# A change to a kernel

A Trainium2 kernel in raw Bass. Each change is traced through the code before it is run; then its result is given, and at the end why.

## The inputs

From the reference program:

~~~python
kernel_name = 'mk_seq_preln_d4_jaxref_r8_d32b67'
~~~

The reference program's inputs, by name, type and shape:

~~~text
L0_attn_hidden_states: float32 [2, 1024, 128]
L0_attn_w_attn: float32 [128, 384]
L0_attn_b_attn: float32 [384]
L0_attn_w_proj: float32 [128, 128]
L0_attn_b_proj: float32 [128]
L0_ffn_w_gate: int32 [384, 128]
L0_ffn_w_up: int32 [384, 128]
L0_ffn_w_down: int32 [128, 384]
L1_attn_Wq: float32 [128, 128]
L1_attn_bq: float32 [128]
L1_attn_Wk: float32 [128, 128]
L1_attn_bk: float32 [128]
L1_attn_Wv: float32 [128, 128]
L1_attn_bv: float32 [128]
L1_ffn_base_W: float32 [128, 128]
L1_ffn_base_b: float32 [128]
L1_ffn_shared_A: float32 [16, 128]
L1_ffn_shared_B: float32 [128, 16]
L1_ffn_routed_A: float32 [6, 16, 128]
L1_ffn_routed_B: float32 [6, 128, 16]
L1_ffn_router_W: float32 [6, 128]
L1_ffn_router_b: float32 [6]
L2_attn_Wq: float32 [128, 128]
L2_attn_bq: float32 [128]
L2_attn_Wk: float32 [128, 128]
L2_attn_bk: float32 [128]
L2_attn_Wv: float32 [128, 128]
L2_attn_bv: float32 [128]
L2_attn_Wo: float32 [128, 128]
L2_attn_bo: float32 [128]
L2_ffn_gate_w: float32 [128, 8]
L2_ffn_w1: float32 [8, 128, 256]
L2_ffn_b1: float32 [8, 256]
L2_ffn_w2: float32 [8, 256, 128]
L2_ffn_b2: float32 [8, 128]
L2_ffn_ln_g: float32 [8, 128]
L2_ffn_ln_b: float32 [8, 128]
L3_attn_W_qkv: float32 [128, 3072]
L3_attn_RF: float32 [16, 64, 64]
L3_attn_W_out: float32 [1024, 128]
L3_attn_b_out: float32 [128]
L3_ffn_gate_w: float32 [8, 128]
L3_ffn_w1: float32 [8, 512, 128]
L3_ffn_w2: float32 [8, 128, 512]
L3_ffn_w3: float32 [8, 512, 128]
~~~

## The kernel

This version passes the check below. Parts that the changes do not touch are left out, as marked.

~~~python
import collections
import itertools
from contextlib import ExitStack
import numpy as np
import concourse.bass as bass
from concourse import mybir
F32 = mybir.dt.float32
BF16 = mybir.dt.bfloat16
F32R = mybir.dt.float32r
I32 = mybir.dt.int32
ALU = mybir.AluOpType
ACT = mybir.ActivationFunctionType
AX = mybir.AxisListType
P = 128
B, S, D = 2, 1024, 128
T = B * S
NT = T // P
CH = 512
NC = T // CH
TPC = CH // P
LN_EPS = 1e-5
class Part:
    def __init__(self, ready, tensor=None, vector=None, scalar=None, gpsimd=None, sync=None,
                 before_norm=None, bias=None, early=True):
        self.ready, self.before_norm, self.bias, self.early = ready, before_norm or {}, bias, early
        self.tensor, self.vector, self.scalar, self.gpsimd, self.sync = tensor, vector, scalar, gpsimd, sync
class Norm:
    def __init__(self, nc, m, k, before, biased, counted):
# ... lines 29 to 34 stand in the diff
        return NC * self.k + c + 1
    def biased_value(self, c):
        return NC * self.biased + c + 1
    def split_xnT(self):
        self.split = tuple(self.m.rounded.take(name, [P, T], F32R) for name in ("x_high", "x_low"))
        self.m.splits += 1
        return self.split
    def split_value(self, c):
        return NC * self.splits_before + c + 1
# ... lines 44 to 46 left out
        return self.m.loaded[area], 16 * self.m.loads[area]
    def done(self, c):
# ... lines 49 to 61 stand in the diff
        self.counted_stats += 1
        dve.wait_ge(*self.before.ready[c])
        for t in range(c * TPC, (c + 1) * TPC):
            last = nc.vector.bn_stats(m.stats[:, t, :], m.x[:, t, :])
        last.then_inc(m.ln_var, 1)
        dve.wait_ge(m.ln_var, 2 * self.value(c) - 1)
# ... lines 68 to 80 stand in the diff
        if self.k == 0:
            pool.wait_ge(m.set_up, 2)
        for c in range(NC):
# ... lines 84 to 97 stand in the diff
        nc, m = self.nc, self.m
        if c == 0 and self.k == 0:
            pool.wait_ge(m.consts_in, 16 * (2 + len(BIASES)))
# ... lines 101 to 115 stand in the diff
            for j in range(TPC):
                last = nc.tensor.transpose(m.ps[:, self.banks[n % len(self.banks)], j * P:(j + 1) * P], m.xn[:, n * TPC + j, :], m.ident[:, :])
# ... lines 118 to 129 stand in the diff
                act.wait_ge(m.ln_xnT, self.value(n))
                nc.scalar.activation(self.split[0][:, n * CH:(n + 1) * CH], m.xnT[:, n * CH:(n + 1) * CH], ACT.Copy).then_inc(m.x_high_set, 1)
            self.copied += 1
def l0_attn(nc, m, A, sem, sb, norm):
    H, HD, PAD, GH = 16, 8, 32, 4
    G = H // GH
    UNITS = B * G
    TB = S // P
# ... lines 138 to 156 left out
    before = sb("l0a_before", [P, CH + P], BF16)
# ... lines 158 to 172 left out
    o = m.xn
    oT = numT[:, 0, :]
# ... lines 175 to 180 stand in the diff
    stack_in = [sem(f"l0a_stack_in{n}") for n in range(BUFS)]
    mrows_in = [sem(f"l0a_mrows_in{n}") for n in range(BUFS)]
# ... lines 183 to 187 left out
    x_done = m.x_done
# ... lines 189 to 194 left out
    def probs(g):
        i = g % RING
        return m.xnT[:, :].rearrange("p (h n) -> p h n", h=GH) if i == 0 else ring[:, i - 1, :, :]
# ... lines 198 to 262 left out
    BANK, FREED, EXPS = {}, {}, {}
# ... lines 264 to 521 left out
    def vector(dve, after):
# ... lines 523 to 575 left out
        def divide(u, qc):
# ... lines 577 to 579 left out
            turned = m.ps[:, BANK["turn_num", u, qc], :].rearrange("p (t h e) -> p t h e", h=GH, e=PAD)
# ... lines 581 to 584 left out
            nc.vector.tensor_tensor(o[:, t0:t0 + TPC, g * GH * HD:(g + 1) * GH * HD].rearrange("p t (h e) -> p t h e", e=HD),
                                    turned[:, :, :, 0:HD], r.unsqueeze(3).broadcast_to([P, TPC, GH, HD]), ALU.mult).then_inc(o_set, 1)
# ... lines 587 to 590 left out
        for c in range(NC):
# ... lines 592 to 594 left out
            nc.vector.tensor_tensor(xs, m.ps[:, c, :].rearrange("p (j d) -> p j d", d=D), xs, ALU.add).then_inc(x_done, 1)
# ... lines 596 to 603 left out
    return Part([(x_done, norm.done(c)) for c in range(NC)], tensor=tensor, vector=vector, scalar=scalar, gpsimd=gpsimd, sync=sync,
                before_norm={"gpsimd": set_ones}, bias="L0_attn_b_proj")
def l0_ffn(nc, m, A, sem, sb, norm):
    F = 384
    FT = F // P
# ... lines 609 to 616 left out
    w_in, w_all = norm.loads(1)
    w_set = sem("l0f_w_set")
    up_done = sem("l0f_up_done")
    sg_done, h_done = sem("l0f_sg_done"), sem("l0f_h_done")
    down_done, x_done = sem("l0f_down_done"), m.x_done
    def sync(sp):
        sp.dma_start(wi[:, :, :], A["L0_ffn_w"]).then_inc(w_in, 16)
    def widen(act):
        act.wait_ge(w_in, w_all)
        nc.scalar.activation(w_up[:, :, :], wi[:, 0:2, :], ACT.Copy).then_inc(w_set, 1)
        nc.scalar.activation(w_down[:, :], wi[:, 2, :], ACT.Copy, scale=SCALE * SCALE).then_inc(w_set, 1)
    def tensor(pe):
        def gates(c):
            norm.wait_xnT(pe, c)
            cs = slice(c * CH, (c + 1) * CH)
            for f in range(FT):
                s = c * FT + f
                if s >= 2:
                    pe.wait_ge(h_done, s - 1)
                for half in range(2):
                    out, lhsT = m.ps[:, 2 * (s % 2) + half, :], w_up[:, half, f * P:(f + 1) * P]
                    nc.tensor.matmul(out, lhsT, x_high[:, cs], start=True, stop=False)
                    nc.tensor.matmul(out, lhsT, x_low[:, cs], start=False, stop=True).then_inc(up_done, 1)
        def down(c):
            if c >= 2:
                pe.wait_ge(x_done, norm.done(c - 2))
            for f in range(FT):
                pe.wait_ge(h_done, c * FT + f + 1)
                for j in range(TPC):
                    mm = nc.tensor.matmul(m.ps[:, 4 + c % 2, j * P:(j + 1) * P], hT[:, c % 2, f, j * P:(j + 1) * P],
                                          w_down[:, f * P:(f + 1) * P], start=(f == 0 and j == 0), stop=(f == FT - 1), skip_group_check=True)
# ... lines 648 to 654 left out
    def scalar(act):
        for s in range(NC * FT):
            norm.copy_xnT(act, s // FT + 1)
            act.wait_ge(up_done, 2 * s + 1)
            nc.scalar.activation(sg[:, s % 2, :], m.ps[:, 2 * (s % 2), :], ACT.Silu, scale=SCALE).then_inc(sg_done, 1)
    def vector(dve, after):
        def add(c):
# ... lines 662 to 677 stand in the diff
    H, HD = 16, 8
    HB = NT // 2
# ... lines 680 to 684 left out
    bcol = sb("l1a_bcol", [P, 2])
    bwide = sb("l1a_bwide", [P, 2, P])
    bias = sb("l1a_bias", [P, 5, D])
# ... lines 688 to 693 left out
    w_in, w_all = norm.loads(8)
# ... lines 695 to 697 left out
    step, exps, x_done = sem("l1a_step"), sem("l1a_exps"), sem("l1a_x_done")
    ORDER = [t for half in range(2) for pos in range(2) for t in range(pos * HB + half * TPC, pos * HB + half * TPC + TPC)]
    def sync(sp):
# ... lines 701 to 703 left out
        sp.dma_start(w[:, 4, :], A["L1_attn_wkvT"][:, 1, :]).then_inc(w_in, 16)
        sp.dma_start(bcol[:, :], A["L1_attn_bcol"]).then_inc(w_in, 16)
# ... lines 706 to 716 stand in the diff
        for j in range(2):
            nc.tensor.matmul(m.ps[:, 0, j * P:(j + 1) * P], wqk[:, j, :], rope[:, :], start=True, stop=True)
# ... lines 719 to 724 stand in the diff
    def tensor(pe):
        pe.wait_ge(rot_set, 1)
        for n, t in enumerate(ORDER):
# ... lines 728 to 732 left out
            nc.tensor.matmul(m.ps[:, n % 4, 0:width], m.xnT[:, t * P:(t + 1) * P], cols, start=True, stop=True).then_inc(mm_done, 1)
    def scalar(act):
        norm.copy_xnT(act, NC - 1)
        for half in range(2):
            act.wait_ge(step, STEPS * half + 4)
            nc.scalar.activation(ex[:, :, :], sc[:, :, :], ACT.Exp, scale=SCALE).then_inc(exps, 1)
    STEPS = 11
    def vector(dve, after):
        count = [0]
        def then(ins):
            ins.then_inc(step, 1)
            count[0] += 1
            dve.wait_ge(step, count[0])
        for n, t in enumerate(ORDER):
            dve.wait_ge(mm_done, n + 1)
            dst, k, b0 = (kv0[:, t, :, :], 2, 0) if t < HB else (qkv1[:, t - HB, :, :], 3, 2)
            nc.vector.tensor_tensor(dst, m.ps[:, n % 4, 0:k * D].rearrange("p (a d) -> p a d", d=D), bias[:, b0:b0 + k, :],
                                    ALU.add).then_inc(taken, 1)
        for half in range(2):
# ... lines 752 to 762 left out
            then(nc.vector.tensor_tensor(sc[:, :, :], sc[:, :, :], mx[:, :].unsqueeze(1).broadcast_to([P, 2, TPC * H]), ALU.subtract))
            x0 = m.x[:, hs, :]
            x1 = m.x[:, HB + half * TPC:HB + (half + 1) * TPC, :]
            nc.vector.scalar_tensor_tensor(out=x0, in0=v0, scalar=0.5, in1=x0, op0=ALU.mult, op1=ALU.add).then_inc(x_done, 1)
            after(dve, half)
# ... lines 768 to 772 left out
            split = lambda a: a.rearrange("p t (h e) -> p t h e", e=HD)
            part = lambda j: prod[:, j, :].rearrange("p (t h e) -> p t h e", h=H, e=HD)
            then(nc.vector.tensor_tensor(part(0), split(v0), weight(0), ALU.mult))
            then(nc.vector.tensor_tensor(part(1), split(v1), weight(1), ALU.mult))
            then(nc.vector.tensor_tensor(prod[:, 0, :], prod[:, 0, :], prod[:, 1, :], ALU.add))
            then(nc.vector.tensor_tensor(x1, x1, tile(prod[:, 0, :]), ALU.add))
            assert count[0] == STEPS * (half + 1)
# ... lines 780 to 786 stand in the diff
    HID = (E + 1) * R
    W = HID + E
# ... lines 789 to 793 left out
    e_, sel_, wte = (sb(f"l1f_{n}", [P, NT, EP]) for n in ("e", "sel", "wte"))
    z, tot, f1 = (sb(f"l1f_{n}", [P, NT]) for n in ("z", "tot", "f1"))
# ... lines 796 to 801 stand in the diff
    y_mm, x_done = sem("l1f_y_mm"), m.x_done
    def sync(sp):
# ... lines 804 to 806 left out
    def tensor(pe):
        pe.wait_ge(w_in, w_all)
        for c in range(NC):
            norm.wait_xnT(pe, c)
            for j in range(TPC):
                t = c * TPC + j
                mm = nc.tensor.matmul(m.ps[:, c, j * W:(j + 1) * W], m.xnT[:, t * P:(t + 1) * P], wa[:, :], start=True, stop=True)
            mm.then_inc(h_mm, 1)
        norm.wait_xnT(pe, NC - 1)
        for c in range(NC + 1):
            if c < NC:
# ... lines 818 to 822 left out
                mm.then_inc(turned, 1)
            if c:
                b = c - 1
                pe.wait_ge(hT_set, b + 1)
                if b >= 2:
                    pe.wait_ge(x_done, norm.done(b - 2))
                for j in range(TPC):
                    t = b * TPC + j
                    y = m.ps[:, 6 + b % 2, j * P:(j + 1) * P]
                    nc.tensor.matmul(y, m.xnT[:, t * P:(t + 1) * P], base[:, :], start=(j == 0), stop=False, skip_group_check=True)
                    mm = nc.tensor.matmul(y, hT[:, b % 2, j * P:(j + 1) * P], wb[:, :], start=False, stop=True, skip_group_check=True)
                mm.then_inc(y_mm, 1)
    def scalar(act):
# ... lines 836 to 838 left out
        for c in range(NC):
            act.wait_ge(turned, c + 1)
            if c >= 2:
                act.wait_ge(y_mm, c - 1)
            nc.scalar.activation(hT[:, c % 2, :], m.ps[0:HID, 4 + c % 2, :], ACT.Copy).then_inc(hT_set, 1)
    STEP_D = 3 + RANK_STEPS
    def vector(dve, after):
        count = [0]
        def then(ins):
            ins.then_inc(step, 1)
            count[0] += 1
            dve.wait_ge(step, count[0])
        L = r.logits
        then(nc.vector.memset(L[:, :, E:EP], -3e38))
        dve.wait_ge(w_in, w_all)
        hview = lambda c: m.ps[:, c, 0:TPC * W].rearrange("p (j w) -> p j w", w=W)
        for c in range(NC):
            dve.wait_ge(h_mm, c + 1)
            ts = slice(c * TPC, (c + 1) * TPC)
            nc.vector.tensor_copy(h[:, ts, E * R:HID], hview(c)[:, :, E * R:HID])
            ins = nc.vector.tensor_tensor(L[:, ts, 0:E], hview(c)[:, :, HID:W], rb[:, :].unsqueeze(1).broadcast_to([P, TPC, E]), ALU.add)
# ... lines 860 to 875 left out
        for c in range(NC):
            ts = slice(c * TPC, (c + 1) * TPC)
            for j in range(TPC):
                t = c * TPC + j
                ins = nc.vector.tensor_tensor(h[:, t, 0:E * R].rearrange("p (e r) -> p e r", r=R),
# ... lines 881 to 890 left out
def l2_attn(nc, m, A, sem, sb, norm):
    H, HD = 16, 8
    G = H // 4
    PAD = 32
    TB = S // P
# ... lines 896 to 903 left out
    early = sb("l2a_early", [P, NT * D])
# ... lines 905 to 916 left out
    norm.bias_late = True
    w_in, w_all = norm.loads(6)
# ... lines 919 to 924 left out
    x_done = m.x_done
# ... lines 926 to 1053 left out
    def vector(dve, after):
# ... lines 1055 to 1062 left out
        for n in range(2 * NC):
            if n + 1 < 2 * NC:
                lower(n + 1)
            if n % 2:
# ... lines 1067 to 1069 left out
                ts = slice(c * TPC, (c + 1) * TPC)
# ... lines 1071 to 1090 left out
        def divide(t):
            dve.wait_ge(n_turned, t + 1)
            turned = m.ps[:, 5, :].rearrange("p (h e) -> p h e", e=PAD)
            nc.vector.tensor_scalar(den[:, t % 2, :], turned[:, :, HD], 1e-6, None, ALU.add).then_inc(den_set, 1)
# ... lines 1095 to 1099 left out
        def add(c):
# ... lines 1101 to 1103 left out
            nc.vector.tensor_tensor(xs, m.ps[:, 6, :].rearrange("p (j d) -> p j d", d=D), xs, ALU.add).then_inc(x_done, 1)
# ... lines 1105 to 1115 left out
    return Part([(x_done, norm.done(c)) for c in range(NC)], tensor=tensor, vector=vector, scalar=scalar, gpsimd=gpsimd, sync=sync,
                before_norm={"gpsimd": clear}, bias="L2_attn_bo", early=False)
def l2_ffn(nc, m, A, sem, sb, norm):
    E, F = 8, 256
    FT = F // P
    W1, W2, B1 = 0, F, 2 * F
    EPS = 1e-6
    STEPS = E * NC
# ... lines 1124 to 1126 left out
    w1_high, w1_low = (m.rounded.take(f"l2f_w1_{n}", [P, 2, F], F32R) for n in ("high", "low"))
# ... lines 1128 to 1130 left out
    gate = sb("l2f_gate", [P, E])
# ... lines 1132 to 1137 left out
    hT = sb("l2f_hT", [P, 2, FT, CH])
# ... lines 1139 to 1147 left out
    w_in = [sem(f"l2f_w_in{u}") for u in range(2)]
    logits, step, exps = sem("l2f_logits"), sem("l2f_step"), sem("l2f_exps")
    wte_set, turned, wteT_set, lnb_mm, lnb_added = (sem(f"l2f_{n}") for n in ("wte_set", "turned", "wteT_set", "lnb_mm", "lnb_added"))
    w1_high_set, w1_low_set, w2_summed, w2_centred, b2_set = (sem(f"l2f_{n}") for n in ("w1_high_set", "w1_low_set", "w2_summed", "w2_centred", "b2_set"))
    up_done, h_done, o_done, z_done, squared = (sem(f"l2f_{n}") for n in ("up_done", "h_done", "o_done", "z_done", "squared"))
    scales, y_set, y_done = (sem(f"l2f_{n}") for n in ("scales", "y_set", "y_done"))
    def sync(sp):
        sp.dma_start(gate[:, :], A["L2_ffn_gate_w"]).then_inc(small_in, 16)
# ... lines 1156 to 1160 left out
        sp.dma_start(b1[:, :, :], A["L2_ffn_w"][:, :, B1:B1 + FT].rearrange("e p n -> p e n")).then_inc(small_in, 16)
        for e in range(E):
            if e >= 2:
                sp.wait_ge(w1_low_set, e - 1)
                sp.wait_ge(w2_centred, e - 1)
            sp.dma_start(w[:, e % 2, :], A["L2_ffn_w"][e, :, 0:2 * F]).then_inc(w_in[e % 2], 16)
    def tensor(pe):
# ... lines 1168 to 1174 stand in the diff
            e, c = divmod(n, NC)
# ... lines 1176 to 1181 stand in the diff
                fs = slice(f * P, (f + 1) * P)
                out = m.ps[:, 2 * (n % 2) + f, :]
                nc.tensor.matmul(out, w1_high[:, e % 2, fs], x_high[:, cs], start=True, stop=False)
                nc.tensor.matmul(out, w1_high[:, e % 2, fs], x_low[:, cs], start=False, stop=False)
                nc.tensor.matmul(out, w1_low[:, e % 2, fs], x_high[:, cs], start=False, stop=True).then_inc(up_done, 1)
        def down(n):
# ... lines 1188 to 1197 left out
            for f in range(FT):
                pe.wait_ge(h_done, FT * n + f + 1)
                for j in range(TPC):
                    mm = nc.tensor.matmul(m.ps[:, 4 + n % 2, j * P:(j + 1) * P], hT[:, n % 2, f, j * P:(j + 1) * P], w2c[:, e % 2, f, :],
                                          start=False, stop=(f == FT - 1), skip_group_check=True)
            mm.then_inc(o_done, 1)
        def turn_weights():
            pe.wait_ge(wte_set, 1)
            for c in range(NC):
# ... lines 1207 to 1210 left out
                mm.then_inc(turned, 1)
# ... lines 1212 to 1229 left out
    def scalar(act):
        def round_weights(e):
            act.wait_ge(w_in[e % 2], 16 * (e // 2 + 1))
            if e >= 2:
                act.wait_ge(up_done, FT * NC * (e - 1))
            nc.scalar.activation(w1_high[:, e % 2, :], w[:, e % 2, W1:W1 + F], ACT.Copy).then_inc(w1_high_set, 1)
# ... lines 1236 to 1238 left out
        def squares(n):
# ... lines 1240 to 1244 left out
            for j in range(TPC):
                ins = nc.scalar.activation(square[:, j, :], z[:, n % 3, j, :], ACT.Square, accum_out=ss[:, n % 4, j:j + 1])
            ins.then_inc(squared, 1)
        def turn(c):
            act.wait_ge(turned, c + 1)
            nc.scalar.activation(wteT[:, c * CH:(c + 1) * CH], m.ps[0:E, 6 + c % 2, :], ACT.Copy).then_inc(wteT_set, 1)
        for n in range(STEPS):
            e, c = divmod(n, NC)
            for f in range(FT):
                act.wait_ge(up_done, FT * n + f + 1)
                if n >= 2:
                    act.wait_ge(o_done, n - 1)
                nc.scalar.activation(hT[:, n % 2, f, :], m.ps[:, 2 * (n % 2) + f, :], ACT.Gelu, bias=b1[:, e, f:f + 1]).then_inc(h_done, 1)
# ... lines 1258 to 1263 left out
            if c == 0 and e + 1 < E:
                round_weights(e + 1)
# ... lines 1266 to 1288 stand in the diff
            nc.gpsimd.tensor_scalar(ve[:, n % 4, :], ss[:, n % 4, :], 1.0 / D, EPS, ALU.mult, ALU.add).then_inc(scales, 1)
            pool.wait_ge(scales, 3 * n + 1)
# ... lines 1291 to 1295 left out
    def vector(dve, after):
        count = [0]
        def then(ins):
            ins.then_inc(step, 1)
            count[0] += 1
            dve.wait_ge(step, count[0])
        def sum_weights(e):
# ... lines 1303 to 1305 left out
            nc.vector.tensor_reduce(w2_mean[:, e % 2, :], w[:, e % 2, W2:W2 + F].rearrange("p (f d) -> p f d", d=D), AX.X, ALU.add).then_inc(w2_summed, 1)
            dve.wait_ge(w2_summed, 2 * e + 1)
            nc.vector.tensor_scalar(w2_mean[:, e % 2, :], w2_mean[:, e % 2, :], 1.0 / D, None, ALU.mult).then_inc(w2_summed, 1)
        def bias_rows():
# ... lines 1310 to 1320 left out
            nc.vector.tensor_scalar(b2[:, :], b2[:, :], b2_mean[:, 0:1], None, ALU.subtract).then_inc(b2_set, 1)
# ... lines 1322 to 1324 left out
            nc.vector.tensor_tensor(b2_low[:, :], b2[:, :], b2_high[:, :], ALU.subtract).then_inc(b2_set, 1)
# ... lines 1326 to 1331 left out
        L = r.logits
# ... lines 1333 to 1353 left out
        def add(n):
# ... lines 1355 to 1358 left out
            for j in range(TPC):
                ins = nc.vector.scalar_tensor_tensor(out=y[:, j, :], in0=z[:, n % 3, j, :], scalar=wrs[:, n % 4, j:j + 1], in1=lng[:, e, :],
                                                     op0=ALU.mult, op1=ALU.mult)
            ins.then_inc(y_set, 1)
# ... lines 1363 to 1369 left out
        for n in range(STEPS):
# ... lines 1371 to 1374 left out
            if n >= 2:
                add(n - 2)
                if n - 2 >= STEPS - NC:
                    after(dve, n - 2 - (STEPS - NC))
# ... lines 1379 to 1382 left out
                dve.wait_ge(lnb_added, NC)
            if c == 0 and e + 1 < E:
# ... lines 1385 to 1391 stand in the diff
    HEADS, DH, R = 16, 64, 64
    RT = HEADS * R // P
    TB = S // P
# ... lines 1395 to 1404 left out
    sel = m.rounded.take("l3a_sel", [P, RT, P], F32R)
# ... lines 1406 to 1413 left out
    knorm = sb("l3a_knorm", [P, B, RT, 32])
    phiq = sb("l3a_phiq", [P, 2, RT, CH])
# ... lines 1416 to 1421 stand in the diff
    k_mm = sem("l3a_k_mm")
    k_relu = sem("l3a_k_relu")
# ... lines 1424 to 1426 left out
    sel_set = knorm_set
# ... lines 1428 to 1434 left out
    N_REC = 7
# ... lines 1436 to 1438 left out
    x_done = m.x_done
    def sync(sp):
        for dst, name in ((wqk, "L3_attn_wqkT"), (rf, "L3_attn_rf"), (wv, "L3_attn_wv"), (wout, "L3_attn_wout"),
                          (sel_in, "L3_attn_sel"), (kmask, "L3_attn_kmask")):
# ... lines 1443 to 1445 left out
    def before_norm(pe):
        pe.wait_ge(w_in, w_all)
# ... lines 1448 to 1452 left out
    def tensor(pe):
# ... lines 1454 to 1517 left out
        def spread(c, r):
# ... lines 1519 to 1521 left out
            nc.tensor.matmul(m.ps[:, 3 + n % 2, :], sel[:, r, :], rn[:, c % 2, :], start=True, stop=True).then_inc(b_mm, 1)
# ... lines 1523 to 1528 left out
            if r == RT - 1:
                mm.then_inc(o_mm, 1)
# ... lines 1531 to 1541 stand in the diff
            tail = c < NC and c % (NC // B) == 0
            b = c // (NC // B)
            if c < NC:
# ... lines 1545 to 1558 left out
    def scalar(act):
        for n in range(4):
            act.wait_ge(prod, n + 1)
# ... lines 1562 to 1568 stand in the diff
            nc.vector.tensor_tensor(flat(wrf_low), m.ps[:, n, :], flat(wrf_high).bitcast(F32), ALU.subtract).then_inc(prod_low, 1)
    def scalar_main(act):
        def s_copy(b):
            act.wait_ge(s_mm, b + 1)
            for q in range(3):
                k = min(3, RT - 3 * q)
                cp = nc.scalar.activation(s_sb[:, b, 3 * q:3 * q + k, :].rearrange("p a b -> p (a b)"), m.ps[:, 4 + q, 0:k * SW], ACT.Copy)
# ... lines 1576 to 1589 left out
        def tail_copy(b, dst, n):
            act.wait_ge(tail_mm, n)
            nc.scalar.activation(dst.rearrange("p (a b) c -> p a (b c)", a=2), m.ps[:, 6:8, :], ACT.Copy).then_inc(tail_act, 1)
        act.wait_ge(sel_set, 1)
# ... lines 1594 to 1604 left out
    def vector(dve, after):
# ... lines 1606 to 1612 left out
        def reciprocals(c, step):
            done = N_REC * c
# ... lines 1615 to 1622 left out
            elif step == 5:
                dve.wait_ge(n_rec, done + 4)
                nc.vector.tensor_copy(high.bitcast(F32R), recip).then_inc(n_rec, 1)
                nc.vector.tensor_scalar(rest, recip, rows[:, 1:2], None, ALU.mult).then_inc(n_rec, 1)
            elif step == 6:
                if c >= 2:
                    dve.wait_ge(b_mm, (c - 1) * RT)
                dve.wait_ge(n_rec, done + 6)
                nc.vector.scalar_tensor_tensor(out=rn[:, c % 2, :], in0=high, scalar=rows[:, 0:1], in1=rest, op0=ALU.mult, op1=ALU.add).then_inc(n_rec, 1)
        def scale(c, r):
            n = c * RT + r
            dve.wait_ge(b_mm, n + 1)
            nc.vector.tensor_tensor(phiq[:, c % 2, r, :], m.ps[:, 3 + n % 2, :], phiq[:, c % 2, r, :], ALU.mult).then_inc(scaled, 1)
        def add(c):
            dve.wait_ge(o_mm, c + 1)
# ... lines 1638 to 1644 stand in the diff
            if c < NC and c % (NC // B) == 0:
                mask_kv(c // (NC // B))
            for r in range(RT):
                if c:
# ... lines 1649 to 1656 stand in the diff
    E, F = 8, 512
    FT = F // P
    W1, W3, W2 = 0, F, 2 * F
# ... lines 1660 to 1664 left out
    w_up = sb("l3f_w_up", [P, WBUFS, 2 * F])
    w_down = sb("l3f_w_down", [P, E, F])
    gate = sb("l3f_gate", [P, E])
# ... lines 1668 to 1671 left out
    earlier = sb("l3f_earlier", [P, P], BF16)
# ... lines 1673 to 1696 left out
    sg = sb_late("l3f_sg", [P, 2, F])
    hT = sb_late("l3f_hT", [P, 2, F])
# ... lines 1699 to 1704 stand in the diff
    logits, shifted, exps, half_added = (m.again() for _ in range(4))
    consts_set, rows_out = m.again(), m.again()
# ... lines 1707 to 1709 left out
    turned, xgT_set, up_done, sg_done, h_done, down_done, y_set = (m.again() for _ in range(7))
    back_in = [m.again() for _ in range(NC)]
    y_done = sem("l3f_y_done")
    def sync(sp):
        sp.dma_start(gate[:, :], gate_dram).then_inc(gate_in, 16)
        for e in range(E):
            sp.dma_start(w_down[:, e, :], w_dram[e, :, W2:W2 + F]).then_inc(w_in, 16)
        rows = m.token_rows.rearrange("(t p) d -> p t d", p=P)
        for c in range(NC):
            sp.wait_ge(m.ln_xn, norm.value(c))
            sp.dma_start(rows[:, c * TPC:(c + 1) * TPC, :], m.xn[:, c * TPC:(c + 1) * TPC, :]).then_inc(rows_out.sem, 16)
        sp.wait_ge(*listed(3))
        for s in range(TILES):
            which = sp.value_load(expert_i[0:1, s:s + 1], min_val=0, max_val=E - 1)
            if s >= WBUFS:
                sp.wait_ge(*up_done(2 * (s - WBUFS + 1)))
            sp.dma_start(w_up[:, s % WBUFS, :], w_dram[bass.ds(which, 1), :, 0:2 * F].rearrange("e p n -> p (e n)")).then_inc(w_up_in[s % WBUFS].sem, 16)
# ... lines 1727 to 1729 left out
        for c in range(NC):
            for half in range(2):
                ts = slice(half * NT + c * TPC, half * NT + (c + 1) * TPC)
                sp.dma_start(back[:, ts, :], rows[:, ts, :]).then_inc(back_in[c].sem, 16)
# ... lines 1734 to 1745 left out
    def gpsimd(pool):
        def gather(s):
            if s >= RING:
                pool.wait_ge(*turned(s - RING + 1))
# ... lines 1750 to 1763 left out
    def tensor(pe):
        pe.wait_ge(gate_in, gate_all)
# ... lines 1766 to 1772 stand in the diff
        nc.tensor.matmul(m.ps[:, 3, 0:E], ones[:, :], chosen_sum[:, :], start=True, stop=True).then_inc(counted.sem, 1)
        ranks = m.ps[:, 4, 0:NX * E]
# ... lines 1775 to 1784 left out
        def turn(s):
# ... lines 1786 to 1788 left out
            nc.tensor.transpose(m.ps[:, 6 + s % 2, 0:P], xg[:, s % RING, :], m.ident[:, :]).then_inc(turned.sem, 1)
        def up(s):
# ... lines 1791 to 1794 left out
            for half, at in enumerate((W1, W3)):
                for f in range(FT):
                    mm = nc.tensor.matmul(m.ps[:, 2 * (s % 2) + half, f * P:(f + 1) * P], w_up[:, s % WBUFS, at + f * P:at + (f + 1) * P],
                                          xgT[:, s % 2, :], start=True, stop=True)
                mm.then_inc(up_done.sem, 1)
# ... lines 1800 to 1820 left out
    def scalar(act):
        norm.copy_xnT(act, NC - 1)
        def silu(s):
            act.wait_ge(*up_done(2 * s + 1))
# ... lines 1825 to 1828 left out
        for s in range(TILES):
            if s + 1 < TILES:
                silu(s + 1)
            if s == 1:
                act.wait_ge(*shifted(1))
                nc.scalar.activation(e1[:, :, :], d1[:, :, :], ACT.Exp, scale=-1.0).then_inc(exps.sem, 1)
                act.wait_ge(*shifted(2))
                nc.scalar.activation(e2[:, :, :], d2[:, :, :], ACT.Exp, scale=-1.0).then_inc(exps.sem, 1)
# ... lines 1837 to 1839 left out
            nc.scalar.activation(y[:, s % RING, :], m.ps[:, 4 + s % 2, 0:D], ACT.Copy).then_inc(y_set.sem, 1)
    TB = NX // 4
    def vector(dve, after):
        n = [0]
        def then(ins):
            ins.then_inc(step, 1)
            n[0] += 1
# ... lines 1847 to 1853 stand in the diff
            then(nc.vector.tensor_tensor(d2[:, :, :], bc(r.second[:, :]), L[:, :, :], ALU.subtract))
            nc.vector.tensor_scalar(d2[:, :, :], d2[:, :, :], 0.0, None, ALU.max).then_inc(shifted.sem, 1)
        def masks():
            then(nc.vector.scalar_tensor_tensor(out=fac[:, :, :], in0=L[:, :, :], scalar=-1.0, in1=L[:, :, :], op0=ALU.mult, op1=ALU.max))
# ... lines 1858 to 1871 left out
        def places():
# ... lines 1873 to 1903 left out
            for q in range(4):
                ts = slice(q * TB, (q + 1) * TB)
# ... lines 1906 to 1953 left out
        for c in range(NC):
            dve.wait_ge(*back_in[c](32))
            for half, z in enumerate((z1, z2)):
                if half:
                    dve.wait_ge(*half_added(c + 1))
                for t in range(c * TPC, (c + 1) * TPC):
                    ins = nc.vector.scalar_tensor_tensor(out=m.x[:, t, :], in0=back[:, half * NT + t, :], scalar=z[:, t:t + 1], in1=m.x[:, t, :],
                                                         op0=ALU.mult, op1=ALU.add)
                ins.then_inc(y_done if half else half_added.sem, 1)
# ... lines 1963 to 1982 left out
    then(nc.vector.scalar_tensor_tensor(out=r.rest[:, :, :], in0=r.is_first[:, :, :], scalar=-3e38, in1=r.logits[:, :, :], op0=ALU.mult, op1=ALU.add))
# ... lines 1984 to 1988 left out
BIASES = ["L0_attn_b_proj", "L1_ffn_base_b", "L2_attn_bo", "L3_attn_b_out"]
# ... lines 1990 to 1998 left out
class Arena:
# ... lines 2000 to 2004 left out
    def take(self, name, shape, dt=F32):
        size = {F32: 4, F32R: 4, I32: 4, BF16: 2}[dt]
        words = (int(np.prod(shape[1:])) * size + 31) // 32 * 8
        assert self.used + words <= self.area.shape[1], (name, self.used, words)
# ... lines 2009 to 2015 left out
def program(nc, A, out, parts):
    with ExitStack() as ctx:
        def sb(name, shape, dt=F32):
            return ctx.enter_context(nc.sbuf_tensor(name, shape, dt))
# ... lines 2020 to 2022 left out
        m.ps = ctx.enter_context(nc.psum_tensor("ps", [P, 8, 512], F32))
# ... lines 2024 to 2027 left out
        m.xn = m.xn1[:, :, 0:D]
        m.xnT = sb("xnT", [P, T])
        m.ident = sb("ident", [P, P])
        m.descending = sb("descending", [P, 8])
        m.stats = sb("stats", [P, NT, 6])
# ... lines 2033 to 2038 stand in the diff
        m.ln_var, m.ln_rstd = sem("ln_var"), sem("ln_rstd")
        m.loaded, m.loads = [sem("loaded0"), sem("loaded1")], [0, 0]
        m.splits, m.x_high_set, m.x_low_set = 0, sem("x_high_set"), sem("x_low_set")
        m.biased, m.x_done = sem("biased"), sem("x_done")
        m.ln_xn, m.ln_turned, m.ln_xnT = sem("ln_xn"), sem("ln_turned"), sem("ln_xnT")
# ... lines 2044 to 2047 left out
        m.bias_of = {name: m.bias[:, n, :] for n, name in enumerate(BIASES)}
# ... lines 2049 to 2054 left out
        for k, name in enumerate(parts):
            sb = arenas[k % 2].fresh()
            norm = Norm(nc, m, k, built[-1][1] if built else start, sum(p.bias is not None for _, p in built),
                        sum(p.ready[0][0] is m.x_done for _, p in built))
# ... lines 2059 to 2077 left out
        last = built[-1][1]
        following = {id(a): b for (a, _), (b, _) in zip(built, built[1:])}
        def after(norm):
            return following[id(norm)].after if id(norm) in following else lambda dve, c: None
        block = ctx.enter_context(nc.Block())
        @block.sync
        def _(sp):
# ... lines 2085 to 2087 left out
            sp.dma_start(m.ident[:, :], A["ident"]).then_inc(m.consts_in, 16)
            sp.dma_start(m.descending[:, :], A["descending"]).then_inc(m.consts_in, 16)
            for n, name in enumerate(BIASES):
                m_bias = m.bias[:, n, :]
                sp.dma_start(m_bias, A[name].broadcast_to([P, D])).then_inc(m.consts_in, 16)
            for k, (norm, part) in enumerate(built):
                if k >= 2:
                    for c in range(NC):
                        sp.wait_ge(*built[k - 2][1].ready[c])
# ... lines 2097 to 2099 left out
            for c in range(NC):
                sp.wait_ge(*last.ready[c])
# ... lines 2102 to 2134 left out
def layouts(a):
# ... lines 2136 to 2155 left out
    before = np.where(np.tril(np.ones((P, P)), -1) > 0, -1e30, 0)
# ... lines 2157 to 2198 left out
    sel, kmask = np.zeros((P, 8, P), np.float32), np.zeros((P, 8, 32), np.float32)
# ... lines 2200 to 2223 left out
~~~

## The check

Each version is built for the chip and then run in the instruction-level simulator with its race detector on. The run must end, and the outputs must be finite and agree with the reference within bounds. A version can fail by a data race, a semaphore race, a deadlock, NaN or inf, wrong values, a read of memory that it has not written, or a refusal by the build. The simulator fills memory that was never written with NaN and refuses most reads of bytes that still belong to an earlier tile.

## Change 1, to the kernel above

~~~diff
--- before.py
+++ after.py
@@ -29,6 +29,7 @@
         self.nc, self.m, self.k, self.before, self.biased, self.counted = nc, m, k, before, biased, counted
         self.early = before.early
         self.banks, self.bias_late = (6, 7), False
+        self.lookahead, self.turn_after, self.behind_low = (3, 3, 4, 4), {0: [before.ready[NC - 1]]}, {}
         self.split, self.splits_before = None, m.splits
         self.counted_stats = self.counted_xn = self.turned = self.copied = 0
     def value(self, c):
@@ -49,13 +50,9 @@
         return NC * self.counted + c + 1
     def after(self, dve, c):
         self.statistics(dve, c)
-        if c and self.early:
-            self.normalise(dve, c - 1)
     def vector(self, dve):
         while self.counted_stats < NC:
             self.statistics(dve, self.counted_stats)
-        while self.counted_xn < NC:
-            self.normalise(dve, self.counted_xn)
     def statistics(self, dve, c):
         nc, m = self.nc, self.m
         assert c == self.counted_stats
@@ -68,13 +65,13 @@
         for t in range(c * TPC, (c + 1) * TPC):
             last = nc.vector.bn_aggr(m.meanvar[:, t, :], m.stats[:, t, :])
         last.then_inc(m.ln_var, 1)
-    def normalise(self, dve, c):
+    def scale(self, act, c):
         nc, m = self.nc, self.m
+        assert c == self.counted_xn
         self.counted_xn += 1
-        dve.wait_ge(m.ln_rstd, 2 * self.value(c))
+        act.wait_ge(m.ln_rstd, 4 * self.value(c))
         for t in range(c * TPC, (c + 1) * TPC):
-            last = nc.vector.tensor_scalar(m.xn[:, t, :], m.x[:, t, :], m.meanvar[:, t, 0:1],
-                                           m.rstd[:, t:t + 1], ALU.subtract, ALU.mult)
+            last = nc.scalar.activation(m.xn[:, t, :], m.x[:, t, :], ACT.Identity, bias=m.shift[:, t:t + 1], scale=m.rstd[:, t:t + 1])
         last.then_inc(m.ln_xn, 1)
     def gpsimd(self, pool, bias):
         nc, m = self.nc, self.m
@@ -84,14 +81,19 @@
             ts = slice(c * TPC, (c + 1) * TPC)
             pool.wait_ge(m.ln_var, 2 * self.value(c))
             nc.gpsimd.tensor_scalar(m.vareps[:, ts], m.meanvar[:, ts, 1], LN_EPS, None, ALU.add).then_inc(m.ln_rstd, 1)
-            pool.wait_ge(m.ln_rstd, 2 * self.value(c) - 1)
+            nc.gpsimd.tensor_scalar(m.shift[:, ts], m.meanvar[:, ts, 0], -1.0, None, ALU.mult).then_inc(m.ln_rstd, 1)
+            pool.wait_ge(m.ln_rstd, 4 * self.value(c) - 2)
             nc.gpsimd.tensor_tensor(m.rstd[:, ts], m.vareps[:, ts], m.power[:, ts], ALU.pow).then_inc(m.ln_rstd, 1)
+            pool.wait_ge(m.ln_rstd, 4 * self.value(c) - 1)
+            nc.gpsimd.tensor_tensor(m.shift[:, ts], m.shift[:, ts], m.rstd[:, ts], ALU.mult).then_inc(m.ln_rstd, 1)
         for c in range(NC):
             if self.split:
                 cs = slice(c * CH, (c + 1) * CH)
                 high, low = self.split
                 pool.wait_ge(m.x_high_set, self.split_value(c))
                 nc.gpsimd.tensor_tensor(low[:, cs], m.xnT[:, cs], high[:, cs].bitcast(F32), ALU.subtract).then_inc(m.x_low_set, 1)
+            if c in self.behind_low:
+                self.behind_low[c](pool)
             if bias is not None and not self.bias_late:
                 self.add_bias(pool, bias, c)
     def add_bias(self, pool, bias, c):
@@ -101,15 +103,15 @@
         xs = m.x[:, c * TPC:(c + 1) * TPC, :]
         pool.wait_ge(m.ln_xn, self.value(c))
         nc.gpsimd.tensor_tensor(xs, xs, bias.unsqueeze(1).broadcast_to([P, TPC, D]), ALU.add).then_inc(m.biased, 1)
-    def wait_xnT(self, pe, c):
+    def wait_xnT(self, pe, c, parted=True):
         nc, m = self.nc, self.m
-        if self.turned == 0:
-            pe.wait_ge(*self.before.ready[NC - 1])
-            if self.k == 0:
-                pe.wait_ge(m.set_up, 2)
-                pe.wait_ge(m.consts_in, 16 * (2 + len(BIASES)))
+        if self.turned == 0 and self.k == 0:
+            pe.wait_ge(m.set_up, 2)
+            pe.wait_ge(m.consts_in, 16 * (2 + len(BIASES)))
         while self.turned < min(c + 2, NC):
             n = self.turned
+            for over in self.turn_after.get(n, []):
+                pe.wait_ge(*over)
             pe.wait_ge(m.ln_xn, self.value(n))
             if n >= len(self.banks):
                 pe.wait_ge(m.ln_xnT, self.value(n - len(self.banks)))
@@ -118,12 +120,16 @@
             last.then_inc(m.ln_turned, 1)
             self.turned += 1
         pe.wait_ge(m.ln_xnT, self.value(c))
-        if self.split:
-            pe.wait_ge(m.x_low_set, self.split_value(c))
+        if self.split and parted:
+            self.wait_parts(pe, c)
+    def wait_parts(self, pe, c):
+        pe.wait_ge(self.m.x_low_set, self.split_value(c))
     def copy_xnT(self, act, c):
         nc, m = self.nc, self.m
         while self.copied < min(c + 1, NC):
             n = self.copied
+            while self.counted_xn < self.lookahead[n]:
+                self.scale(act, self.counted_xn)
             act.wait_ge(m.ln_turned, self.value(n))
             nc.scalar.activation(m.xnT[:, n * CH:(n + 1) * CH], m.ps[:, self.banks[n % len(self.banks)], :], ACT.Copy).then_inc(m.ln_xnT, 1)
             if self.split:
@@ -175,6 +181,7 @@
     scratch = A["scratch"]
     parts_out = [sem(f"l0a_parts_out{b}") for b in range(B)]
     w_in, w_all = norm.loads(8)
+    norm.lookahead = (2, 3, 4, 4)
     v_ones, cleared, tails_in = sem("l0a_v_ones"), sem("l0a_cleared"), sem("l0a_tails_in")
     p_mm, high_set, rest_set, mid_set, low_set = (sem(f"l0a_{n}") for n in ("p_mm", "high_set", "rest_set", "mid_set", "low_set"))
     v_mm, v_set = sem("l0a_v_mm"), sem("l0a_v_set")
@@ -662,16 +669,20 @@
             dve.wait_ge(down_done, c + 1)
             xs = m.x[:, c * TPC:(c + 1) * TPC, :]
             nc.vector.tensor_tensor(xs, m.ps[:, 4 + c % 2, :].rearrange("p (j d) -> p j d", d=D), xs, ALU.add).then_inc(x_done, 1)
-            after(dve, c)
         for c in range(NC):
             for f in range(FT):
                 s = c * FT + f
                 dve.wait_ge(up_done, 2 * s + 2)
                 dve.wait_ge(sg_done, s + 1)
                 nc.vector.tensor_tensor(hT[:, c % 2, f, :], m.ps[:, 2 * (s % 2) + 1, :], sg[:, s % 2, :], ALU.mult).then_inc(h_done, 1)
+            if c == NC - 1:
+                for k in range(c - 1):
+                    after(dve, k)
             if c:
                 add(c - 1)
+        after(dve, NC - 2)
         add(NC - 1)
+        after(dve, NC - 1)
     return Part([(x_done, norm.done(c)) for c in range(NC)], tensor=tensor, vector=vector, scalar=scalar, sync=sync,
                 before_norm={"scalar": widen})
 def l1_attn(nc, m, A, sem, sb, norm):
@@ -706,11 +717,14 @@
         sp.dma_start(bias[:, 0, :], A["L1_attn_bkv"][0:1, :].broadcast_to([P, D])).then_inc(w_in, 16)
         sp.dma_start(bias[:, 1, :], A["L1_attn_bkv"][1:2, :].broadcast_to([P, D])).then_inc(w_in, 16)
         sp.dma_start(bias[:, 4, :], A["L1_attn_bkv"][1:2, :].broadcast_to([P, D])).then_inc(w_in, 16)
-    def widen(dve):
-        dve.wait_ge(w_in, w_all)
+    norm.turn_after = {}
+    def widen(act):
+        act.wait_ge(w_in, w_all)
         for j in range(2):
-            ins = nc.vector.tensor_copy(bwide[:, j, :], bcol[:, j:j + 1].broadcast_to([P, P]))
+            ins = nc.scalar.activation(bwide[:, j, :], bcol[:, j:j + 1].broadcast_to([P, P]), ACT.Copy)
         ins.then_inc(widened, 1)
+        for c in range(2):
+            norm.scale(act, c)
     def rotate(pe):
         pe.wait_ge(w_in, w_all)
         pe.wait_ge(widened, 1)
@@ -719,6 +733,7 @@
             mm = nc.tensor.matmul(m.ps[:, 0, (2 + j) * P:(3 + j) * P], bwide[:, j, :], rope[:, :], start=True, stop=True)
         mm.then_inc(rot_mm, 1)
     def take_rotated(act):
+        widen(act)
         act.wait_ge(rot_mm, 1)
         nc.scalar.activation(w[:, 2:4, :].rearrange("p a b -> p (a b)"), m.ps[:, 0, 0:2 * P], ACT.Copy)
         nc.scalar.activation(bias[:, 2:4, :].rearrange("p a b -> p (a b)"), m.ps[:, 0, 2 * P:4 * P], ACT.Copy).then_inc(rot_set, 1)
@@ -780,7 +795,7 @@
         after(dve, 2)
         after(dve, 3)
     return Part([(x_done, 1), (x_done, 2), (step, STEPS), (step, 2 * STEPS)], tensor=tensor, vector=vector, scalar=scalar, sync=sync,
-                before_norm={"vector": widen, "tensor": rotate, "scalar": take_rotated})
+                before_norm={"tensor": rotate, "scalar": take_rotated})
 def l1_ffn(nc, m, A, sem, sb, norm):
     E, R = 6, 16
     EP = 8
@@ -796,6 +811,7 @@
     h = sb("l1f_h", [P, NT, HID])
     hT = sb("l1f_hT", [HID, 2, CH])
     w_in, w_all = norm.loads(4)
+    norm.lookahead, norm.turn_after = (2, 2, 3, 4), {}
     filled = sem("l1f_filled")
     h_mm, step, exps = sem("l1f_h_mm"), sem("l1f_step"), sem("l1f_exps")
     h_set, turned, hT_set = sem("l1f_h_set"), sem("l1f_turned"), sem("l1f_hT_set")
@@ -1168,7 +1184,7 @@
         pe.wait_ge(small_in, small_all)
         for t in range(NT):
             if t % TPC == 0:
-                norm.wait_xnT(pe, t // TPC)
+                norm.wait_xnT(pe, t // TPC, parted=False)
             mm = nc.tensor.matmul(m.ps[:, 5, t * E:(t + 1) * E], m.xnT[:, t * P:(t + 1) * P], gate[:, :], start=True, stop=True)
         mm.then_inc(logits, 1)
         def up(n):
@@ -1176,6 +1192,8 @@
             cs = slice(c * CH, (c + 1) * CH)
             if c == 0:
                 pe.wait_ge(w1_low_set, e + 1)
+            if e == 0:
+                norm.wait_parts(pe, c)
             if n >= 2:
                 pe.wait_ge(h_done, FT * (n - 1))
             for f in range(FT):
@@ -1266,23 +1284,26 @@
             if n:
                 squares(n - 1)
         squares(STEPS - 1)
+    def split_weights(pool, e):
+        pool.wait_ge(w1_high_set, e + 1)
+        if e >= 2:
+            pool.wait_ge(up_done, FT * NC * (e - 1))
+        nc.gpsimd.tensor_tensor(w1_low[:, e % 2, :], w[:, e % 2, W1:W1 + F], w1_high[:, e % 2, :].bitcast(F32), ALU.subtract).then_inc(w1_low_set, 1)
+    norm.behind_low = {0: lambda pool: split_weights(pool, 0)}
     def gpsimd(pool):
-        def split_weights(e):
-            pool.wait_ge(w1_high_set, e + 1)
-            if e >= 2:
-                pool.wait_ge(up_done, FT * NC * (e - 1))
-            nc.gpsimd.tensor_tensor(w1_low[:, e % 2, :], w[:, e % 2, W1:W1 + F], w1_high[:, e % 2, :].bitcast(F32), ALU.subtract).then_inc(w1_low_set, 1)
+        def centre_weights(e):
             pool.wait_ge(w2_summed, 2 * e + 2)
             if e >= 2:
                 pool.wait_ge(o_done, NC * (e - 1))
             for f in range(FT):
                 ins = nc.gpsimd.tensor_scalar(w2c[:, e % 2, f, :], w[:, e % 2, W2 + f * D:W2 + (f + 1) * D], w2_mean[:, e % 2, f:f + 1], None, ALU.subtract)
             ins.then_inc(w2_centred, 1)
-        split_weights(0)
+        centre_weights(0)
         for n in range(STEPS):
             e, c = divmod(n, NC)
             if c == 0 and e + 1 < E:
-                split_weights(e + 1)
+                split_weights(pool, e + 1)
+                centre_weights(e + 1)
             if n >= 4:
                 pool.wait_ge(y_set, n - 3)
             pool.wait_ge(squared, n + 1)
@@ -1385,7 +1406,8 @@
                 sum_weights(e + 1)
         for n in (STEPS - 2, STEPS - 1):
             add(n)
-            after(dve, n - (STEPS - NC))
+            if n < STEPS - 1:
+                after(dve, n - (STEPS - NC))
     return Part([(y_done, STEPS - NC + c + 1) for c in range(NC)], tensor=tensor, vector=vector, scalar=scalar, gpsimd=gpsimd, sync=sync,
                 early=False)
 def l3_attn(nc, m, A, sem, sb, norm):
@@ -1416,6 +1438,7 @@
     sel_in = phiq[:, 0, 0:2, :].rearrange("p a (b c) -> p (a b) c", c=P)
     recip, high, rest = (phik[:, n // 2, n % 2 * CH:(n % 2 + 1) * CH] for n in range(3))
     norm.banks = (7,)
+    norm.lookahead, norm.turn_after = (1, 2, 3, 4), {}
     w_in, w_all = norm.loads(8)
     prod = sem("l3a_prod")
     prod_high, prod_low = sem("l3a_prod_high"), sem("l3a_prod_low")
@@ -1531,11 +1554,11 @@
         def finish(c):
             pe.wait_ge(n_rec, N_REC * (c + 1))
             pe.wait_ge(tail_act, 2 * (c // (NC // B)) + 2)
-            if c:
-                pe.wait_ge(x_done, norm.done(c - 1))
             for r in range(RT + 1):
                 if r < RT:
                     spread(c, r)
+                if r == 1 and c:
+                    pe.wait_ge(x_done, norm.done(c - 1))
                 if r:
                     outputs(c, r - 1)
         for c in range(NC + 1):
@@ -1562,7 +1585,6 @@
             nc.scalar.activation(wrf_high[:, 4 * n:4 * n + 4, :].rearrange("p a b -> p (a b)"), m.ps[:, n, :], ACT.Copy).then_inc(prod_high, 1)
     def low_products(dve):
         dve.wait_ge(w_in, w_all)
-        nc.vector.tensor_copy(sel[:, :, :], sel_in).then_inc(sel_set, 1)
         for n in range(4):
             dve.wait_ge(prod_high, n + 1)
             flat = lambda a: a[:, 4 * n:4 * n + 4, :].rearrange("p a b -> p (a b)")
@@ -1638,7 +1660,7 @@
             dve.wait_ge(m.biased, norm.biased_value(c))
             xs = m.x[:, c * TPC:(c + 1) * TPC, :]
             nc.vector.tensor_tensor(xs, m.ps[:, 5, :].rearrange("p (j d) -> p j d", d=D), xs, ALU.add).then_inc(x_done, 1)
-            after(dve, c)
+        nc.vector.tensor_copy(sel[:, :, :], sel_in).then_inc(sel_set, 1)
         knorms(0)
         knorms(1)
         for c in range(NC + 1):
@@ -1649,8 +1671,11 @@
                     scale(c - 1, r)
                 if c < NC:
                     reciprocals(c, r)
+            if c >= 2:
+                after(dve, c - 2)
             if c:
                 add(c - 1)
+        after(dve, NC - 1)
     return Part([(x_done, norm.done(c)) for c in range(NC)], tensor=tensor, vector=vector, scalar=scalar_main, sync=sync,
                 before_norm={"tensor": before_norm, "scalar": scalar, "vector": low_products}, bias="L3_attn_b_out")
 def l3_ffn(nc, m, w_dram, gate_dram, sem, sb, sb_late, norm):
@@ -1699,6 +1724,7 @@
     y = sb_late("l3f_y", [P, RING, D])
     back = sb_late("l3f_back", [P, NX, D])
     gate_in, gate_all = norm.loads(1)
+    norm.lookahead, norm.turn_after = (3, 3, 3, 4), {}
     w_in = sem("l3f_w_in")
     w_up_in = [m.again() for _ in range(WBUFS)]
     step = sem("l3f_step")
@@ -1766,7 +1792,7 @@
         for t in range(NT):
             if t % TPC == 0:
                 norm.wait_xnT(pe, t // TPC)
-            last = nc.tensor.matmul(m.ps[:, 5, t * E:(t + 1) * E], m.xnT[:, t * P:(t + 1) * P], gate[:, :], start=True, stop=True)
+            last = nc.tensor.matmul(m.ps[:, 0, t * E:(t + 1) * E], m.xnT[:, t * P:(t + 1) * P], gate[:, :], start=True, stop=True)
         last.then_inc(logits.sem, 1)
         pe.wait_ge(*consts_set(8))
         pe.wait_ge(*marked(3))
@@ -1847,7 +1873,7 @@
             dve.wait_ge(step, n[0])
         dve.wait_ge(*logits(1))
         L = r.logits
-        then(nc.vector.tensor_copy(L[:, :, :].rearrange("p t e -> p (t e)"), m.ps[:, 5, 0:NT * E]))
+        then(nc.vector.tensor_copy(L[:, :, :].rearrange("p t e -> p (t e)"), m.ps[:, 0, 0:NT * E]))
         bc = lambda a: a.unsqueeze(2).broadcast_to([P, NT, E])
         def distances():
             nc.vector.tensor_tensor(d1[:, :, :], bc(r.first[:, :]), L[:, :, :], ALU.subtract).then_inc(shifted.sem, 1)
@@ -2033,6 +2059,7 @@
         m.meanvar = sb("meanvar", [P, NT, 2])
         m.vareps = sb("vareps", [P, NT])
         m.rstd = sb("rstd", [P, NT])
+        m.shift = sb("shift", [P, NT])
         m.power = sb("power", [P, NT])
         m.bias = sb("bias", [P, len(BIASES), D])
         m.consts_in, m.x_in, m.set_up, m.out_written = sem("consts_in"), [sem(f"x_in{c}") for c in range(NC)], sem("set_up"), sem("out_written")
~~~

### Trace

1. Hunks, in order.
- Norm gains `lookahead`, `turn_after`, `behind_low`.
- `normalise` on VectorE becomes `scale` on ScalarE: reads `m.x`, `m.rstd`, `m.shift`; writes `m.xn`; increments `ln_xn`.
- The gpsimd norm makes four increments of `ln_rstd` per chunk and writes `m.shift`.
- `wait_xnT` takes its initial wait from `turn_after`; `wait_parts` is split off.
- `copy_xnT` calls `scale`.
- l0_attn sets lookahead (2,3,4,4).
- l0_ffn moves its `after` calls.
- l1_attn moves `widen` to ScalarE, with `turn_after` empty.
- l1_ffn sets (2,2,3,4), empty.
- l2_ffn defers the x_low wait, runs `split_weights(0)` from `behind_low`, and drops the last `after`.
- l3_attn sets (1,2,3,4), empty; moves a wait in `finish`, the `sel` copy, and the `after` calls.
- l3_ffn sets (3,3,3,4), empty; its logits go to bank 0.
- `m.shift` is allocated.

2. The arithmetic. `shift = -mean`, then `shift *= rstd`, and Identity gives rstd*x - mean*rstd, equal to (x-mean)*rstd up to fp32 rounding. For k=0, c=0, value is 1: vareps raises `ln_rstd` to 1, shift to 2, `pool.wait_ge(m.ln_rstd, 2)`, pow to 3, wait 3, mult to 4, and ScalarE waits 4. For k=7, c=3 the value is 32 and the wait 128. Each dependent Pool read has a wait, which the GPSIMD reference in the Trainium skill asks for across cores. All operands are SBUF, fp32, with [P,1] scale and bias, which ScalarE takes.

3. Does moving the reader of `m.x` to ScalarE lose an order that VectorE's queue gave? The l0_ffn `add(c)` waits `down_done`, which follows gates on xnT chunk c, its transpose, and `ln_xn`. The attention adds wait `biased`, and the pool waits `ln_xn`. l1_attn writes x only after all 16 matmuls in ORDER. l2_ffn adds follow logits over all chunks. Every writer sits behind `ln_xn`.

4. Can the next layer's statistics overwrite `meanvar`, `rstd` or `shift` too early? The next `ln_var` needs the chunk's ready value, which follows the step-3 chain, and hence the old `scale`. Ordered.

5. `m.xn` is `o` in l0_attn. ScalarE writes chunk 0 for l0_ffn after `ln_rstd`, so after `x_done` of chunk 0, which follows the projection of that chunk. Any other use of xn in l2_attn is in left-out lines.

6. l0_ffn on VectorE: at c=3 `range(2)` gives after(0), after(1), then add(2), after(2), add(3), after(3). The statistics assertion sees 0,1,2,3, and add(1) ran at c=2. PE `down(2)` waits x_done of chunk 0, from add(0) at c=1; `down(3)` waits add(1). No cycle.

7. l0_ffn on ScalarE: s=0 calls `copy_xnT(1)`: scales 0,1,2 and copies 0,1. PE gates(0) turns 0,1; gates(1) turns 2, already scaled. s=3 calls copy 2, which first scales 3, and gates(2) turns 3. s=6 copies 3. This progresses.

8. l1_attn: ScalarE widens, scales 0,1, then waits `rot_mm`; PE `rotate` waits `widened`, which comes before the scales. Later `copy_xnT(3)` starts at counted_xn=2, so the assertion holds. Rotate writes bank 0; l0_ffn's readers of it are behind `h_done` 12, which PE waited for in down(3). Banks 6 and 7 are free, since l0_ffn used 0 to 5 and its norm copies ended. Broadcasting `bcol[:, j:j+1]` as a source is a plain read; both bwide writes are on the FIFO engine, and the second increments.

9. l1_ffn drops the wait on ready[3]. Its h matmul writes banks 0 to 3, whose l1_attn readers on VectorE ran before the first x_done; `ln_xn` of chunk 0 implies them. Lookahead (2,2,3,4): PE turns 0,1, then chunk 2 at wait_xnT(1). ScalarE must reach copy 2 without needing chunk 1's results; lines 836 to 838 are left out.

10. l2_ffn: logits read only xnT, so `parted=False` is sound. `up` for e=0 has n=c=0..3 and calls `wait_parts(pe, c)`, so x_low of each chunk is awaited before its first read; x_high precedes x_low by the pool's wait. `split_weights(0)` runs after low chunk 0 and waits `w1_high_set` 1; the pool finished every rstd before that loop, so ScalarE can still scale and copy. The first `round_weights(0)` site is hidden, but the printed `copy_xnT` needs nothing further from the pool. `w1_low_set` counts 1, then 2 at n=0, once per expert. `behind_low` is assigned in the part's body, and the pool program is emitted later inside the Block.

11. l2_ffn to l3_attn: without the ready wait, could PE overwrite bank 4 or 5 before z of step 31 is taken? ScalarE runs squares(31) before its l3_attn scales, and those read z. A transpose needs `ln_xn`, so the z writes are finished. Statistics 3 come from `norm.vector`, as the `while` shows.

12. The sel copy: `sel_in` lies in phiq[:,0,0:2]. VectorE waited `w_in` in `low_products`, and ScalarE waits `sel_set` 1 before it writes phiq. The copy still makes the first increment of `knorm_set`, ahead of knorms. VectorE reaches it after the `prod_high` waits of `low_products`, which ScalarE meets before its `sel_set` wait, and after statistics that depend on l2_ffn, so there is no loop.

13. Could lookahead (1,2,3,4) deadlock? PE `wait_xnT(0)` turns 0 and then waits `ln_xn` of chunk 1, which ScalarE gives only on entering copy 1. If the scalar program copies chunk 0 and then waits on matmuls of chunk 0, both stop. Copying one chunk ahead avoids it. Lines 1576 to 1589 are left out, so this stays open. The values (2,3,4,4) in l0_attn are exactly those that a one-at-a-time consumer needs.

14. `finish(c)`: r=0 spreads 0; r=1 spreads 1, waits x_done, then runs outputs(c,0). The wait still precedes the first write of bank 5. Spreads use banks 3 and 4. reciprocals(1) precede add(0) in VectorE's loop, so `n_rec` 14 arrives. The after calls run at c=2,3,4 and the end: 0,1,2,3, each behind its add.

15. l3_ffn logits in bank 0: bank 5 may still be read by add(3), which explains the move. Old q reads of bank 0 precede scaled phiq, which PE awaited before its last outputs (partly hidden). The VectorE copy reads bank 0 too, and up(0), which rewrites it, needs listed tiles computed after that copy. Transposes in banks 6 and 7 follow `tail_act` 4, awaited in finish(3). Lookahead 3 needs after(2), which VectorE issues without needing l3_ffn.

16. `m.shift` adds 64 bytes per partition; the total cannot be formed.

17. Weighing. No printed line fails. The riskiest new access is the bank 0 logits write before l3_attn ends, closed by PE's wait for scaled phiq and by VectorE's order. The remaining exposure is the lookahead of l3_attn and l1_ffn against hidden copy order, which would be a deadlock. The forecast is a pass.

Verdict before the run: it passes the check (chance of passing: 77 in 100).

### Result

The version passed the check. It also gave the right result on a Trainium2 chip.

## Why change 1 passed

A near version failed with a data race:

~~~text
PsumBankConflict: PSUM bank conflict (core 0): PE WRITE(ps) and the earlier DVE READ(ps) both use PSUM bank 5, partitions 0-31, and nothing orders them: the earlier instruction is DVE instruction #1565 and engine PE is only synchronized with DVE instructions through #1564.
Prior Instruction I-11212 : DVE TensorTensor wait:S[biased]>=16 out=[dt.float32@x_set+1536:[[2048, 128], [1, 512]]] in=[dt.float32@ps_set+2560:[[4096, 128], [1, 512]], dt.float32@x_set+1536:[[2048, 128], [1, 512]]] op=AluOpType.add  update:S[x_done]++1
[cut]
~~~

From that version to this one:

~~~diff
--- before.py
+++ after.py
@@ -1793,5 +1793,5 @@
             if t % TPC == 0:
                 norm.wait_xnT(pe, t // TPC)
-            last = nc.tensor.matmul(m.ps[:, 5, t * E:(t + 1) * E], m.xnT[:, t * P:(t + 1) * P], gate[:, :], start=True, stop=True)
+            last = nc.tensor.matmul(m.ps[:, 0, t * E:(t + 1) * E], m.xnT[:, t * P:(t + 1) * P], gate[:, :], start=True, stop=True)
         last.then_inc(logits.sem, 1)
         pe.wait_ge(*consts_set(8))
@@ -1874,5 +1874,5 @@
         dve.wait_ge(*logits(1))
         L = r.logits
-        then(nc.vector.tensor_copy(L[:, :, :].rearrange("p t e -> p (t e)"), m.ps[:, 5, 0:NT * E]))
+        then(nc.vector.tensor_copy(L[:, :, :].rearrange("p t e -> p (t e)"), m.ps[:, 0, 0:NT * E]))
         bc = lambda a: a.unsqueeze(2).broadcast_to([P, NT, E])
         def distances():
~~~

The easiest place to break is the hand-over from `l3_attn` to `l3_ffn`. `norm.lookahead, norm.turn_after = (3, 3, 3, 4), {}` removes TensorE's wait on `before.ready[NC - 1]`, so chunk 0's gate matmuls can start while VectorE's last attention add is pending.

That add reads `m.ps[:, 5, :]`. In the near version the gate matmul also wrote `m.ps[:, 5, t * E:(t + 1) * E]`. The message shows that pair: a PE write, and the DVE add waiting `S[biased]>=16`, which is chunk 3 of the fourth bias. TensorE was ordered only through #1564, and the add is #1565. The message states the deciding rule, and the PSUM page gives it too: two engines on one bank and quadrant must be ordered, whatever the columns.

Here the matmul writes `m.ps[:, 0, t * E:(t + 1) * E]` and the copy reads bank 0. The last add does not touch that bank. VectorE reads up to #1564 are already ordered before TensorE, as the message says. ScalarE's attention reads precede, in its FIFO, the `ln_xnT` increment for which `wait_xnT` waits. The new copy is ordered by `logits`, and later rewrites by the routing that depends on it. Before the change, `pe.wait_ge(*self.before.ready[NC - 1])` protected bank 5.

The trace in hindsight. The forecast was right. Step 15 decided it: it saw that add(3) may still read bank 5 and that the gate result therefore moved to bank 0. 

Step 15 leaned on lines left out for TensorE's wait on the scaled phiq. The near message supports it, since TensorE is ordered through #1564. "Old q reads of bank 0" was a guess about who used the bank.

Steps 9 and 13 left open whether ScalarE's copy order fits the lookahead values of `l1_ffn` and `l3_attn`. The pass shows no deadlock there. Step 5 left other uses of `m.xn` open, and the race detector reported none. The SBUF total of step 16 also fits. The reported chip run gave the right result.

To carry over. When a change drops the wait for the previous stage's last result before TensorE starts, list every PSUM bank that the early matmuls write and check that no still-pending read or write on another engine uses it.
